# A change to a kernel

A Trainium2 kernel in raw Bass. Each change is traced through the code before it is run; then its result is given, and at the end why.

## The inputs

From the reference program:

~~~python
kernel_name = 'mk_seq_postln_d1_jaxref_r4_444ed0'
_drawn_inputs = setup_inputs
def setup_inputs(seed: int=0):
    np.random.seed(seed)
    _w = jnp.asarray
    def _L0_attn_setup():
        import jax, jax.numpy as jnp
        import numpy as np
        STAGES = 3
        CAUSAL = True
        def sine_positional_encoding(T, D, dtype=jnp.float32):
            pos = jnp.arange(T, dtype=dtype)[:, None]
            i = jnp.arange(D)[None, :]
            angle = pos / jnp.power(jnp.asarray(10000.0, dtype), (2 * (i // 2)).astype(dtype) / D)
            return jnp.where(i % 2 == 0, jnp.sin(angle), jnp.cos(angle))
        key = jax.random.key(seed)
        kX, kWp, kbp, kWf, kbf = jax.random.split(key, 5)
        B, T, D = (4, 1024, 256)
        X = jax.random.normal(kX, (B, T, D), dtype=jnp.float32)
        Wp = jax.random.normal(kWp, (D, (STAGES + 1) * D), dtype=jnp.float32) / np.sqrt(D)
        bp = jnp.zeros(((STAGES + 1) * D,), dtype=jnp.float32)
        Wf = jax.random.normal(kWf, (D, STAGES * D), dtype=jnp.float32) / np.sqrt(D)
        bf = jnp.zeros((STAGES * D,), dtype=jnp.float32)
        return {'X': X, 'Wp': Wp, 'bp': bp, 'Wf': Wf, 'bf': bf}
    _L0_attn_in = _L0_attn_setup()
    def _L0_ffn_setup():
        import jax, jax.numpy as jnp
        import numpy as np
        DIM = 256
        HIDDEN = 768
        SCALE = 1.0 / 127.0
        def _dequant(w_int, dtype):
            return w_int.astype(dtype) * jnp.asarray(SCALE, dtype)
        key = jax.random.key(seed)
        k_x, k_g, k_u, k_d = jax.random.split(key, 4)
        x = jax.random.normal(k_x, (4, 512, DIM), dtype=jnp.float32)
        w_gate = jax.random.randint(k_g, (HIDDEN, DIM), -127, 128, dtype=jnp.int32)
        w_up = jax.random.randint(k_u, (HIDDEN, DIM), -127, 128, dtype=jnp.int32)
        w_down = jax.random.randint(k_d, (DIM, HIDDEN), -127, 128, dtype=jnp.int32)
        return {'x': x, 'w_gate': w_gate, 'w_up': w_up, 'w_down': w_down}
    _L0_ffn_in = _L0_ffn_setup()
    _d = {'L0_attn_X': _L0_attn_in['X'], 'L0_attn_Wp': _L0_attn_in['Wp'], 'L0_attn_bp': _L0_attn_in['bp'], 'L0_attn_Wf': _L0_attn_in['Wf'], 'L0_attn_bf': _L0_attn_in['bf'], 'L0_ffn_w_gate': _L0_ffn_in['w_gate'], 'L0_ffn_w_up': _L0_ffn_in['w_up'], 'L0_ffn_w_down': _L0_ffn_in['w_down']}
    _x0 = _d['L0_attn_X']
    _d['L0_attn_X'] = jax.random.normal(jax.random.fold_in(jax.random.key(seed), 1), (4, 2048, 256), dtype=_x0.dtype)
    del _x0
    return _d
def setup_inputs(seed=0):
    import zlib
    import numpy as np
    out = dict(_drawn_inputs(seed))
    spreads = {'L0_attn_bp': (0.0, 0.1), 'L0_attn_bf': (0.0, 0.1)}
    factors = {}
    for name, (base, spread) in spreads.items():
        noise = np.random.default_rng([zlib.crc32(name.encode()), seed]).standard_normal(out[name].shape)
        drawn = base * np.exp(spread * noise) if base else spread * noise
        out[name] = jnp.asarray(drawn.astype(out[name].dtype))
    for name, factor in factors.items():
        out[name] = (out[name] * factor).astype(out[name].dtype)
    return out
~~~

## The kernel

This version passes the check below. Parts that the changes do not touch are left out, as marked.

~~~python
from contextlib import ExitStack
import numpy as np
import concourse.bass as bass
from concourse import mybir
F32 = mybir.dt.float32
F16 = mybir.dt.float16
I32 = mybir.dt.int32
F32R = mybir.dt.float32r
ALU = mybir.AluOpType
ACT = mybir.ActivationFunctionType
P = 128
NB, T, D = 4, 2048, 256
NS = 3
# ... lines 14 to 19 stand in the diff
QW = CQ * NB
NSUB, CS = 4, 16
TSLOT = 3
XTS = 3
XSS = 4
PBK = 4
KT = D // P
NL = 2 * P
HID = 768
HM = HID // P
# ... lines 30 to 40 stand in the diff
        def sb(name, shape, dt=F32, scope=ctx):
            return scope.enter_context(nc.sbuf_tensor(name, shape, dt))
        def sem(name):
            return ctx.enter_context(nc.semaphore(name))
        def turned(i):
            return i % 2
        def taps(m):
            return slice(0, P) if turned(m // 2) else slice(P - 1, NL - 1)
# ... lines 49 to 55 stand in the diff
        scl = sb("scl", [P, 3], I32)
        iscl = sb("iscl", [P, 3], I32)
# ... lines 58 to 65 left out
        with ExitStack() as ffn:
            sg = sb("sg", [P, 3, NTOK], F32, ffn)
            hf = sb("hf", [P, 3, NTOK], F32, ffn)
            hh = sb("hh", [P, 2, HM, NTOK], F16, ffn)
# ... lines 70 to 81 stand in the diff
            xr = sb("xr", [P, 2, NB, D], F32, ffn)
            wq = sb("wq", [P, 3, 2 * HID], F16, ffn)
            xh = sb("xh", [P, 2, KT, NTOK], F16, ffn)
            xl = sb("xl", [P, 2, KT, NTOK], F16, ffn)
            x1 = sb("x1", [P, 2, NB, D], F32, ffn)
            x1n = sb("x1n", [P, 3, NB, D], F32, ffn)
        xs = sb("xs", [P, XSS, 2, KT, P], F32R)
# ... lines 89 to 94 stand in the diff
        yh1 = sb("yh1", [P, NA, W], F16)
        yl1 = sb("yl1", [P, NA, W], F16)
# ... lines 97 to 105 stand in the diff
        wu = wq[:, 1].rearrange("p (k h) -> p k h", k=KT)
# ... lines 107 to 126 stand in the diff
        f_hi = sem("f_hi")
        f_rows = sem("f_rows")
        f_stored = sem("f_stored")
        wfx_ready = sem("wfx_ready")
        xt_in = [sem(f"xt_in{k}") for k in range(XTS)]
# ... lines 132 to 136 left out
        proj_used = sem("proj_used")
# ... lines 138 to 143 left out
        norm_sum = sem("norm_sum")
# ... lines 145 to 147 left out
        yh_ready = sem("yh_ready")
# ... lines 149 to 163 stand in the diff
        id_in = sem("id_in")
        w_in = [sem(f"w_in{k}") for k in range(2)]
        w_cast = sem("w_cast")
        xr_in = [sem(f"xr_in{k}") for k in range(2)]
        x1_ready = sem("x1_ready")
# ... lines 169 to 189 left out
        xview = X.rearrange("b (a t) d -> t a b d", t=P)
# ... lines 191 to 202 stand in the diff
            return 16 * (m // 2 + 1)
        def add_x(eng, k):
            eng.tensor_tensor(x1[:, k % 2].rearrange("p b (g c) -> p b g c", g=NG),
                              y[:, :, k, :].rearrange("p g (c b) -> p b g c", b=NB),
                              xr[:, k % 2].rearrange("p b (g c) -> p b g c", g=NG), ALU.add).then_inc(x1_ready, 1)
# ... lines 208 to 211 left out
        with nc.Block() as block:
# ... lines 213 to 219 stand in the diff
                    src = bass.AP(tensor=fscr_ap.tensor, offset=(i * D + g * CG + j * CS) * (2 * NL),
                                  ap=[[2, P], [2 * NL, CS], [1, 2 * P]])
                    sp.dma_start(toep[:, slot(s)], src).then_inc(toep_in[slot(s)], 16)
                def load_piece(q):
                    src = bass.AP(tensor=fscr_ap.tensor, offset=q * CQ * (2 * NL), ap=[[2, P], [2 * NL, CQ], [1, 2 * P]])
                    sp.dma_start(toep[:, 0, q % 2 * CQ:(q % 2 + 1) * CQ], src).then_inc(piece_in[q % 2], 16)
# ... lines 226 to 235 stand in the diff
                for m in range(2 * NA):
                    p, a = m // NA, m % NA
                    if m + XTS < 2 * NA:
                        sp.wait_ge(x_lo, NB * (m + 1))
# ... lines 240 to 268 left out
                sp.wait_ge(g_out[1], NA // 2 * 48)
# ... lines 270 to 275 stand in the diff
                            sp.wait_ge(toep_done, 2 * s + 2)
                            load_filter(s + TSLOT)
                        if u < NU - 1:
                            if u < NU - NG:
                                sp.wait_ge(sq_done, NG * NSEG + u * NSEG + 2 * j + 2)
# ... lines 281 to 299 stand in the diff
                for k in range(3):
                    sp.wait_ge(x1_ready, k + 1)
# ... lines 302 to 310 left out
            def _(pe):
                def project(n):
# ... lines 313 to 316 left out
                    for k in range(KT):
                        if n == 0:
                            pe.wait_ge(wp_lo, k + 1)
                        for q, (hx, hw) in enumerate(((0, 0), (0, 1), (1, 0))):
                            mm = pe.matmul(b_proj[n % PBK][:, :], xs[:, n % XSS, hx, k, :],
                                           wps[:, hw, k, p * 512:(p + 1) * 512],
                                           start=(k == 0 and q == 0), stop=(k == KT - 1 and q == 2))
                    mm.then_inc(proj_done, 1)
                def state(u, k):
                    n = u * NE + k
                    e0 = k if turned(u // NG) else NA - 1 - k
# ... lines 328 to 339 stand in the diff
                    s = u * NSUB + q // 2
                    if part == 0:
                        if m < NQ + 2:
                            pe.wait_ge(piece_in[q % 2], (m // 2 + 1) * 16)
# ... lines 344 to 388 stand in the diff
                    if k >= 1:
                        pe.wait_ge(xl_ready, k * KT)
                    for t in range(KT):
                        for b in range(NB):
                            mm = pe.transpose(b_t[t][:, b * P:(b + 1) * P], x1n[:, k % 3, b, t * P:(t + 1) * P], ident[:])
# ... lines 394 to 402 left out
                def gate_part(k, m):
                    if m >= 2 or k >= 1:
                        pe.wait_ge(sg_ready, k * HM + m - 1)
                    ffn_up(k, m, wg, b_g[m % 2]).then_inc(g_done, 1)
# ... lines 407 to 422 left out
                for n in range(NT):
                    project(n)
                    if n == 5:
                        pe.wait_ge(s_wf, 48)
                        for m in range(6):
                            for h in range(2):
# ... lines 429 to 452 stand in the diff
                            state(u, k)
                        if k == 0 and 1 <= u < NU:
                            toeplitz(u, NQ - 1, 1)
                        if u + 1 < NU:
                            if k % 2:
# ... lines 458 to 486 stand in the diff
                for k in range(NA):
# ... lines 488 to 500 left out
            def _(act):
                def split(n):
                    m, b = n // NB, n % NB
                    if b == 0:
# ... lines 505 to 511 stand in the diff
                def first_squares(s):
                    act.wait_ge(proj_used, NB * (2 * s + 2))
                    for g in range(NG):
                        if NG * s + g:
# ... lines 516 to 527 stand in the diff
                        if u >= 2:
                            act.wait_ge(st_done, (u - 1) * NE)
                    if u * NQ + q >= 1:
                        act.wait_ge(yl_ready, u * NQ + q)
                    cols = slice(q * QW, (q + 1) * QW)
                    nc.scalar.activation(b_y[:, :].rearrange("p (a w) -> p a w", w=QW), y[:, u % NG, :, cols], ACT.Copy,
                                         scale=scale(u)).then_inc(ys_ready, 1)
                    nc.scalar.activation(yh[u % 2][:, :, cols], y[:, u % NG, :, cols], ACT.Copy,
                                         scale=scale(u)).then_inc(yh_ready, 1)
                def evacuate(u, q):
                    m = u * NQ + q
# ... lines 539 to 545 stand in the diff
                    nc.scalar.activation(gate[:, 2 * s:2 * s + 2], y[:, u % NG, 2 * s:2 * s + 2], ACT.Square,
                                         accum_out=nrm[:, u % NG, s:s + 1]).then_inc(sq_done, 1)
                def cast(e):
                    act.wait_ge(w_in[e % 2], (e // 2 + 1) * 16)
                    nc.scalar.activation(wq[:, e // 2, e % 2 * HID:(e % 2 + 1) * HID], wi[:, e % 2], ACT.Copy).then_inc(
# ... lines 551 to 578 left out
                for n in range(NT):
                    split(n)
                    if n == 0:
# ... lines 582 to 584 left out
                        act.dma_start(wp[:, :, 512:1024], WP[:, :, 512:1024]).then_inc(wp_in, 16)
                    if n == 6:
# ... lines 587 to 610 stand in the diff
                        h = (n - 42) // 8
# ... lines 612 to 618 stand in the diff
                    if n == 2:
                        first_squares(NSEG - 1)
# ... lines 621 to 625 left out
                high(1, 0)
# ... lines 627 to 637 stand in the diff
                            high(u + 2, 0)
# ... lines 639 to 644 left out
                        if k in (0, 2, 4) and 0 <= u - 1 < NU - NG:
                            square(u - 1, 5 + k // 2)
# ... lines 647 to 657 stand in the diff
                    silu(k, 1)
# ... lines 659 to 675 left out
            def _(dve):
# ... lines 677 to 680 left out
                def collect(n):
# ... lines 682 to 687 left out
                    if p == 0:
# ... lines 689 to 692 left out
                        nc.vector.tensor_tensor(
                            st[:, s, 0].rearrange("p g (c b) -> p (g c) b", b=NB)[:, :, b],
                            src[:, D:2 * D], bp[:, D:2 * D], ALU.add).then_inc(proj_used, 1)
                    else:
                        nc.vector.tensor_tensor(
                            st[:, s].rearrange("p s g (c b) -> p (s g c) b", b=NB)[:, :, b],
# ... lines 699 to 705 stand in the diff
                                            ALU.logical_shift_right).then_inc(ebits_ready, 1)
                    dve.wait_ge(ebits_ready, u + 1)
                    k = u % 3
                    nc.vector.tensor_scalar(scl[:, k:k + 1], ebits[:], -float(1 << 23), float(199 << 23),
                                            ALU.mult, ALU.add)
                    nc.vector.tensor_scalar(iscl[:, k:k + 1], ebits[:], float(1 << 23), float(55 << 23),
# ... lines 712 to 725 stand in the diff
                        dve.wait_ge(toep_out, NQ * (u + 1))
                    dve.wait_ge(r_done, n + 1)
# ... lines 728 to 730 left out
                def low(u, q):
# ... lines 732 to 787 left out
                for n in range(NT):
# ... lines 789 to 791 left out
                    if n == 5:
                        dve.wait_ge(s_wf, 48)
                        for m in range(6):
                            dve.wait_ge(f_done, m // 3 * 3 + 3)
                            nc.vector.tensor_scalar(ftmp[:, m * P:(m + 1) * P], bank[m // 3][:, m % 3 * P:(m % 3 + 1) * P],
                                                    bfc[:, m:m + 1], None, ALU.add).then_inc(f_tmp, 1)
                    if n == 7:
                        for m in range(6):
# ... lines 800 to 805 stand in the diff
                    if n == 5:
                        factors(0)
                    if n == 8:
                        factors(1)
# ... lines 810 to 817 stand in the diff
                            factors(u + 2)
                        if k <= 1 and u >= 1:
# ... lines 820 to 852 stand in the diff
                    product(k, 1)
# ... lines 854 to 865 left out
                sum2(NA - 1)
# ... lines 867 to 879 stand in the diff
                    else:
                        pool.wait_ge(z_done, u * NE + a)
# ... lines 882 to 885 left out
                def add(k):
                    pool.wait_ge(xr_in[k % 2], (k // 2 + 1) * 16)
                    add_x(nc.gpsimd, k)
                def root(slot, count):
                    pool.wait_ge(mean_ready, count)
                    nc.gpsimd.tensor_tensor(rs[:, slot], mv[:, slot, :, 1], epst[:], ALU.add).then_inc(var_ready, 1)
                    nc.gpsimd.tensor_tensor(nb[:, slot], mv[:, slot, :, 0], minus[:], ALU.mult).then_inc(neg_ready, 1)
                    pool.wait_ge(var_ready, count)
                    nc.gpsimd.tensor_tensor(rs[:, slot], rs[:, slot], mhalf[:], ALU.pow).then_inc(root_ready, 1)
                    pool.wait_ge(root_ready, count)
                    pool.wait_ge(neg_ready, count)
                    nc.gpsimd.tensor_tensor(nb[:, slot], nb[:, slot], rs[:, slot], ALU.mult).then_inc(rstd, 1)
                def low_h(k, m):
# ... lines 899 to 924 stand in the diff
                    low_h(k, 0)
# ... lines 926 to 940 left out
def tables():
    k = np.arange(P)
# ... lines 943 to 968 stand in the diff
    arrays = {
        "XT": X.reshape(NB, NA, P, KT, P).transpose(4, 3, 1, 0, 2),
        "X": X,
        "WP": np.asarray(L0_attn_Wp)[:, cols].reshape(KT, P, (NS + 1) * D).transpose(1, 0, 2),
        "BP": np.asarray(L0_attn_bp)[cols],
# ... lines 974 to 980 stand in the diff
        "WDT": np.asarray(L0_ffn_w_down).T.reshape(HM, P, D).transpose(1, 0, 2),
# ... lines 982 to 991 left out
~~~

## The check

Each version is built for the chip and then run in the instruction-level simulator with its race detector on. The run must end, and the outputs must be finite and agree with the reference within bounds. A version can fail by a data race, a semaphore race, a deadlock, NaN or inf, wrong values, a read of memory that it has not written, or a refusal by the build. The simulator fills memory that was never written with NaN and refuses most reads of bytes that still belong to an earlier tile.

## Change 1, to the kernel above

~~~diff
--- before.py
+++ after.py
@@ -14,6 +14,8 @@
 NA = T // P
 NG, CG = 4, 64
 W = NB * CG
+KEEP = 47
+NF = P // 2
 NU = NS * NG
 NE = NA - 1
 NQ, CQ = 8, 8
@@ -30,11 +32,10 @@
 NTOK = NB * P
 NSEG = 8
 EPS = 1e-5
-BSC = 2.0 ** -3
 XS = 2.0 ** 10
 HS = 2.0 ** -2
 QS = 1.0 / 127.0
-def program(nc, XT, X, WP, BP, WF, BFC, BFR, POSR, EF, EI, STEP, SEL, ONES, IDENT, WGT, WUT, WDT, OUT):
+def program(nc, XT, X, WP, BP, WF, BFC, BFR, POSR, CM, CB, EF, EI, ONES, IDENT, WGT, WUT, WDT, OUT):
     fscr_ap = nc.dram_tensor("filter_rows", [NS * D, NL * 2], F16).ap()
     gate_ap = nc.dram_tensor("gates", [NS, NA, P, NG * W], F32).ap()
     with ExitStack() as ctx:
@@ -49,7 +50,6 @@
         bank = [ctx.enter_context(nc.psum_tensor(f"bank{i}", [P, 512], F32)) for i in range(8)]
         y = sb("y", [P, NG, NA, W])
         ones = sb("ones", [P, P])
-        pb = sb("pb", [P, 2, W], F16)
         nrm = sb("nrm", [P, NG, NSEG])
         total = sb("total", [P, 1])
         ebits = sb("ebits", [P, 1], I32)
@@ -70,12 +70,12 @@
             hl = sb("hl", [P, 2, HM, NTOK], F16, ffn)
             zz = sb("zz", [P, NB, D], F32, ffn)
             oo = sb("oo", [P, 2, NB, D], F32, ffn)
-        ef = sb("ef", [P, NA, 4, P], F16)
+        ef = sb("ef", [P, NA, 2, P], F16)
         ei = sb("ei", [P, 2, T])
-        step = sb("step", [P, NE, P], F16)
-        sel = sb("sel", [P, NA, P], F16)
-        wfx = sb("wfx", [P, NU, 2, 2, CG])
-        bfr = sb("bfr", [P // 2, NS * D])
+        wfx = sb("wfx", [P, NU, 2, CG])
+        bfr = sb("bfr", [P, NS * D])
+        prod = sb("prod", [P, 3, 2, W])
+        xt = sb("xt", [P, XTS, KT, NB, P])
         with ExitStack() as ffn:
             ident = sb("ident", [P, P], F32, ffn)
             wi = sb("wi", [P, 2, HID], I32, ffn)
@@ -89,6 +89,10 @@
         bp = sb("bp", [P, (NS + 1) * D])
         posr = sb("posr", [P, 2, 2, P])
         bfc = sb("bfc", [P, NS * D // P])
+        cb = sb("cb", [P, 4])
+        cm = sb("cm", [P, 2, 2, P])
+        wf = sb("wf", [P, 2, NS * D])
+        spare = sb("spare", [P, 512])
         yh0 = sb("yh0", [P, NA, W], F16)
         yl0 = sb("yl0", [P, NA, W], F16)
         toep = sb("toep", [P, TSLOT, CS, 2 * P], F16)
@@ -97,9 +101,6 @@
         with nc.sbuf_tensor("wps", [P, 2, KT, (NS + 1) * D], F32R) as wps:
             pass
         gate = sb("gate", [P, NA, W])
-        prod = sb("prod", [P, 2, 2, 2, W])
-        gz = sb("gz", [P, 3, 2, W])
-        pv = sb("pv", [P // 2, W])
         yh, yl = (yh0, yh1), (yl0, yl1)
         junk = yl1[:, 0:NA // NSEG]
         wg = wq[:, 0].rearrange("p (k h) -> p k h", k=KT)
@@ -107,20 +108,18 @@
         wd = wq[:, 2].rearrange("p (k h) -> p k h", k=HM)
         wp = toep[:, 0].rearrange("p c l -> p (c l)").bitcast(F32).rearrange("p (k e) -> p k e", k=KT)
         st = toep[:, 1:3].rearrange("p u c l -> p (u c l)").bitcast(F32).rearrange("p (n s g w) -> p n s g w", n=2, s=2, g=NG)
-        xt = [v.rearrange("p (k b t) -> p k b t", k=KT, b=NB) for v in (
-            prod[:, 0].rearrange("p r j w -> p (r j w)"), prod[:, 1].rearrange("p r j w -> p (r j w)"),
-            gz[:, 0:2].rearrange("p n j w -> p (n j w)"))]
-        wf = yh0[:].rearrange("p a w -> p (a w)").bitcast(F32)[:, 0:2 * NS * D].rearrange("p (h e) -> p h e", h=2)
         frow = yl0[:].rearrange("p a w -> p (a w)")[:, 0:NS * D // P * NL * 2].rearrange("p (m l h) -> p m l h", h=2, l=NL)
         ftmp = yh1[:].rearrange("p a w -> p (a w)").bitcast(F32)[:, 0:NS * D]
-        b_toep, b_state, b_copy, b_out, b_y, b_pre = bank[0], bank[1], bank[2:4], bank[4:6], bank[6], bank[7]
+        b_state, b_out, b_y, b_norm = bank[1], bank[4:6], bank[6], bank[7]
         b_proj = bank[2:6]
-        b_t, b_g, b_u, b_d = (bank[0], bank[6]), (bank[7], bank[2]), (bank[1], bank[3]), (bank[4], bank[5])
+        b_t, b_g, b_u, b_d = (bank[0], bank[6]), (bank[7], bank[2]), (bank[3], bank[1]), (bank[4], bank[5])
         s_wf = sem("s_wf")
         wp_in = sem("wp_in")
         bp_in = sem("bp_in")
         s_tab = sem("s_tab")
         s_ones = sem("s_ones")
+        s_cm = sem("s_cm")
+        c_done = sem("c_done")
         f_done = sem("f_done")
         f_zero = sem("f_zero")
         f_tmp = sem("f_tmp")
@@ -149,15 +148,8 @@
         yl_ready = sem("yl_ready")
         toep_done = sem("toep_done")
         toep_out = sem("toep_out")
-        pre_done = sem("pre_done")
-        pv_ready = sem("pv_ready")
-        pb_zero = sem("pb_zero")
-        pb_hi = sem("pb_hi")
-        pb_ready = sem("pb_ready")
         st_done = sem("st_done")
-        st_copied = sem("st_copied")
         mult_done = sem("mult_done")
-        gz_ready = sem("gz_ready")
         r_done = sem("r_done")
         z_done = sem("z_done")
         gated = sem("gated")
@@ -191,12 +183,15 @@
         oview = OUT.rearrange("b (a t) d -> t a b d", t=P)
         w_src = [w[:, h * n:(h + 1) * n] for w, n in ((WGT, 1), (WUT, 1), (WDT, HM // 2)) for h in range(2)]
         NT = NA * NB
+        c_bank = (bank[6], bank[7], bank[1])
         def scale(u):
             return scl[:, u % 3:u % 3 + 1].bitcast(F32)
         def unscale(u):
             return iscl[:, u % 3:u % 3 + 1].bitcast(F32)
         def slot(s):
             return (s - NSUB) % TSLOT
+        def b_toep(u, q):
+            return bank[2] if u and q % 2 else bank[0]
         def loads(s):
             return 16 * ((s - NSUB - 1) // TSLOT + 1)
         def staged(m):
@@ -213,7 +208,7 @@
             @block.sync
             def _(sp):
                 def load_x(m):
-                    sp.dma_start(xt[m % XTS], XT[:, :, m % NA]).then_inc(xt_in[m % XTS], 16)
+                    sp.dma_start(xt[:, m % XTS], XT[:, :, m % NA]).then_inc(xt_in[m % XTS], 16)
                 def load_filter(s):
                     u, j = s // NSUB, s % NSUB
                     i, g = u // NG, u % NG
@@ -226,10 +221,15 @@
                 def load_gate(u, q):
                     sp.dma_start(gate[:, 4 * q:4 * q + 4], gate_ap[u // NG, 4 * q:4 * q + 4, :, u % NG * W:(u % NG + 1) * W]
                                  .rearrange("a p w -> p a w")).then_inc(gate_in[q], 16)
+                def load_rows(k):
+                    sp.dma_start(xr[:, k % 2], xview[:, k]).then_inc(xr_in[k % 2], 16)
+                def load_weights(e):
+                    sp.dma_start(wi[:, e % 2].rearrange("p (k h) -> p k h", k=w_src[e].shape[1]), w_src[e]).then_inc(
+                        w_in[e % 2], 16)
                 load_x(0)
                 sp.wait_ge(wp_in, 16)
                 load_x(1)
-                sp.dma_start(wf, WF).then_inc(s_wf, 16)
+                sp.dma_start(wf[:], WF).then_inc(s_wf, 16)
                 sp.dma_start(posr[:], POSR).then_inc(s_wf, 16)
                 sp.dma_start(bfc[:], BFC).then_inc(s_wf, 16)
                 load_x(2)
@@ -270,6 +270,12 @@
                 load_filter(NSUB + 2)
                 load_gate(0, 3)
                 for u in range(NU):
+                    if u == NU - 2:
+                        load_rows(0)
+                        load_weights(0)
+                        load_weights(1)
+                        load_rows(1)
+                        sp.dma_start(ident[:], IDENT).then_inc(id_in, 16)
                     for j in range(4):
                         s = NSUB * (u + 1) + j
                         if s + TSLOT < NU * NSUB:
@@ -281,19 +287,9 @@
                             else:
                                 sp.wait_ge(gated, u * NA + 4 * j + 4)
                             load_gate(u + 1, j)
-                def load_rows(k):
-                    sp.dma_start(xr[:, k % 2], xview[:, k]).then_inc(xr_in[k % 2], 16)
-                def load_weights(e):
-                    sp.dma_start(wi[:, e % 2].rearrange("p (k h) -> p k h", k=w_src[e].shape[1]), w_src[e]).then_inc(
-                        w_in[e % 2], 16)
                 def store(k):
                     sp.wait_ge(oo_ready, k * NB + NB + 1)
                     sp.dma_start(oview[:, k], oo[:, k % 2]).then_inc(out_done[k % 2], 16)
-                load_rows(0)
-                load_weights(0)
-                load_weights(1)
-                load_rows(1)
-                sp.dma_start(ident[:], IDENT).then_inc(id_in, 16)
                 for e in range(2, 6):
                     sp.wait_ge(w_cast, e - 1)
                     load_weights(e)
@@ -328,12 +324,10 @@
                     if k == 0:
                         pe.wait_ge(yl_ready, NQ * (u + 1))
                     if n >= 1:
-                        pe.wait_ge(st_copied, n)
-                    for q, (e, v) in enumerate(((0, yh), (0, yl), (2, yh))):
-                        for h in range(2):
-                            mm = pe.matmul(b_state[:, h * W:(h + 1) * W], ef[:, e0, e + h, :], v[u % 2][:, k, :],
-                                           start=(k == 0 and q == 0 and h == 0),
-                                           stop=(k == NE - 1 and q == 2), skip_group_check=True)
+                        pe.wait_ge(mult_done, n)
+                    for q, (e, v) in enumerate(((0, yh), (0, yl), (1, yh))):
+                        mm = pe.matmul(b_state[:, 0:W], ef[:, e0, e, :], v[u % 2][:, k, :],
+                                       start=(k == 0 and q == 0), stop=(k == NE - 1 and q == 2), skip_group_check=True)
                     mm.then_inc(st_done, 1)
                 def toeplitz(u, q, part):
                     m = u * NQ + q
@@ -344,45 +338,32 @@
                         elif q % 2 == 0:
                             pe.wait_ge(toep_in[slot(s)], loads(s))
                         pe.wait_ge(yl_ready, m + 1)
+                        if m == NQ + 1:
+                            pe.wait_ge(proj_used, 2 * NT)
                         if m >= 1:
-                            pe.wait_ge(toep_out, m)
+                            pe.wait_ge(toep_out, m if m <= NQ else m - 1)
                     for c in range(part * CQ // 2, (part + 1) * CQ // 2):
                         lag = toep[:, slot(s) if u else 0, q % 2 * CQ + c, :].rearrange("p (t h) -> p h t", h=2)
                         cols = slice((q * CQ + c) * NB, (q * CQ + c + 1) * NB)
-                        dst = b_toep[:, c * 64:(c + 1) * 64]
+                        dst = b_toep(u, q)[:, c * 64:(c + 1) * 64]
                         pe.matmul(dst, lag[:, 0], yh[u % 2][:, :, cols], start=True, stop=False)
                         pe.matmul(dst, lag[:, 0], yl[u % 2][:, :, cols], start=False, stop=False)
                         mm = pe.matmul(dst, lag[:, 1], yh[u % 2][:, :, cols], start=False, stop=True)
                     if part == 1:
                         mm.then_inc(toep_done, 1)
-                def prefix(u, p, chunks):
-                    pe.wait_ge(yl_ready, u * NQ + 2 * p + 2)
-                    if p == 0 and u >= 1:
-                        pe.wait_ge(pv_ready, u)
-                    cols = slice(p * W // 4, (p + 1) * W // 4)
-                    for a in chunks:
-                        for v in (yh, yl):
-                            mm = pe.matmul(b_pre[:, cols], step[:, a, :], v[u % 2][:, a, cols],
-                                           start=(a == 0 and v is yh), stop=(a == NE - 1 and v is yl))
-                    if p == 3 and a == NE - 1:
-                        mm.then_inc(pre_done, 1)
                 def norm(u):
                     pe.wait_ge(sq_done, NG * NSEG if u < NG else NG * NSEG + (u - NG + 1) * NSEG)
-                    pe.matmul(b_pre[:, W:W + NSEG], ones[:], nrm[:, u % NG, :],
+                    pe.matmul(b_norm[:, 0:NSEG], ones[:], nrm[:, u % NG, :],
                               start=True, stop=True).then_inc(norm_done, 1)
                 def readout(u, a):
                     n = u * NE + a - 1
                     e0 = NA - 1 - a if turned(u // NG) else a
-                    dst = b_out[n % 2][:, 0:W]
                     if n >= 2:
                         pe.wait_ge(z_done, n - 1)
-                    if a == 1:
-                        pe.wait_ge(pb_ready, u + 1)
-                    pe.matmul(dst, sel[:, a, :], pb[:, u % 2, :], start=True, stop=False)
-                    pe.wait_ge(gz_ready, n + 1)
+                    pe.wait_ge(mult_done, n + 1)
                     for h in range(2):
-                        mm = pe.matmul(dst, ei[:, h, e0 * P:(e0 + 1) * P], gz[:, n % 3, h, :],
-                                       start=False, stop=(h == 1))
+                        mm = pe.matmul(b_out[n % 2][:, 0:W], ei[:, h, e0 * P:(e0 + 1) * P], prod[:, n % 3, h, :],
+                                       start=(h == 0), stop=(h == 1))
                     mm.then_inc(r_done, 1)
                 def transposes(k):
                     pe.wait_ge(x1n_ready, k * NB + NB)
@@ -429,24 +410,29 @@
                                 mm = pe.matmul(bank[m // 3][:, m % 3 * P:(m % 3 + 1) * P], wf[:, h, m * P:(m + 1) * P],
                                                posr[:, turned(m // 2), h, :], start=(h == 0), stop=(h == 1))
                             mm.then_inc(f_done, 1)
+                    if 14 <= n < 14 + NS:
+                        i = n - 14
+                        pe.wait_ge(s_cm, 48)
+                        pe.wait_ge(f_tmp, 6)
+                        for r in range(2):
+                            for h in range(2):
+                                mm = pe.matmul(c_bank[i][:, r * D:(r + 1) * D], cm[:, h, r, :], wf[:, h, i * D:(i + 1) * D],
+                                               start=(h == 0), stop=(h == 1))
+                        mm.then_inc(c_done, 1)
                 pe.wait_ge(wp_lo, 3)
                 pe.wait_ge(s_ones, 16)
-                pe.wait_ge(s_tab, 112)
+                pe.wait_ge(s_tab, 64)
+                pe.wait_ge(wfx_ready, 2 * NS)
                 for n in range(NT):
                     project(NT + n)
                     if n == 5:
                         norm(0)
-                        pe.wait_ge(f_tmp, 6)
                     if n == 8:
                         pe.wait_ge(norm_sum, 1)
                         norm(1)
                     if n % 6 == 4 and 1 <= n // 6 <= NQ:
                         toeplitz(0, n // 6 - 1, 0)
                         toeplitz(0, n // 6 - 1, 1)
-                    if n % 12 == 4 and 1 <= n // 12 <= 4:
-                        if n == 16:
-                            pe.wait_ge(norm_sum, 2)
-                        prefix(0, n // 12 - 1, range(NE))
                 for u in range(NU + 1):
                     for k in range(NA):
                         if u < NU and k < NE:
@@ -458,29 +444,23 @@
                                 toeplitz(u + 1, k // 2, 0)
                             elif k:
                                 toeplitz(u + 1, k // 2 - 1, 1)
-                            if k == 3 and u + 2 < NU:
-                                pe.wait_ge(norm_sum, u + 3)
-                            if k == NA - 1:
-                                prefix(u + 1, 3, range(NE))
-                            elif k >= 3:
-                                prefix(u + 1, (k - 3) // 4, range((k - 3) % 4 * 4, min((k - 3) % 4 * 4 + 4, NE)))
                         if k == 1 and u + 2 < NU:
-                            pe.wait_ge(pv_ready, u + 1)
+                            pe.wait_ge(norm_sum, u + 2)
                             norm(u + 2)
-                        if k == 9 and u == NU - 1:
+                        if k == 11 and u == NU - 1:
                             pe.wait_ge(id_in, 16)
+                            pe.wait_ge(toep_out, NU * NQ)
                             transposes(0)
-                        if k == 13 and u == NU - 1:
+                        if k == 14 and u == NU - 1:
                             pe.wait_ge(w_cast, 6)
-                            pe.wait_ge(pv_ready, NU)
+                            pe.wait_ge(norm_sum, NU)
                             gate_part(0, 0)
                         if k >= 2 and u < NU:
                             readout(u, k - 1)
                         if k == NA - 1 and u == NU - 1:
-                            pe.wait_ge(st_copied, NU * NE)
                             up_part(0, 0)
+                            gate_part(0, 1)
                             pe.wait_ge(mult_done, NU * NE)
-                            gate_part(0, 1)
                             up_part(0, 1)
                         if k == 0 and u >= 1:
                             readout(u - 1, NA - 1)
@@ -505,7 +485,7 @@
                         act.wait_ge(xt_in[m % XTS], (m // XTS + 1) * 16)
                     if n >= XSS:
                         act.wait_ge(proj_done, n - XSS + 1)
-                    src = xt[m % XTS][:, :, b, ::-1] if n < NT else xt[m % XTS][:, :, b, :]
+                    src = xt[:, m % XTS][:, :, b, ::-1] if n < NT else xt[:, m % XTS][:, :, b, :]
                     nc.scalar.activation(xs[:, n % XSS, 0], src, ACT.Copy).then_inc(x_hi, 1)
                 def weights(ks, cols):
                     nc.scalar.activation(wps[:, 0, ks, cols], wp[:, ks, cols], ACT.Copy).then_inc(wp_hi, 1)
@@ -516,12 +496,6 @@
                             act.wait_ge(sq_done, NG * s + g)
                         nc.scalar.activation(junk, y[:, g, 2 * s:2 * s + 2, :], ACT.Square,
                                              accum_out=nrm[:, g, s:s + 1]).then_inc(sq_done, 1)
-                def copy(u, k):
-                    n = u * NE + k
-                    act.wait_ge(st_done, n + 1)
-                    if n >= 2:
-                        act.wait_ge(mult_done, n - 1)
-                    nc.scalar.copy(b_copy[n % 2][:, :], b_state[:, :]).then_inc(st_copied, 1)
                 def high(u, q):
                     if q == 0:
                         act.wait_ge(scale_ready, u + 1)
@@ -539,7 +513,7 @@
                     act.wait_ge(toep_done, m + 1)
                     nc.scalar.activation(
                         y[:, u % NG, :, q * QW:(q + 1) * QW].rearrange("p a (c b) -> p c a b", b=NB),
-                        b_toep[:, :].rearrange("p (c a b) -> p c a b", c=CQ, b=NB), ACT.Copy,
+                        b_toep(u, q)[:, :].rearrange("p (c a b) -> p c a b", c=CQ, b=NB), ACT.Copy,
                         scale=unscale(u)).then_inc(toep_out, 1)
                 def square(u, s):
                     act.wait_ge(gated, u * NA + 2 * s + 2)
@@ -587,24 +561,15 @@
                         act.wait_ge(wp_in, 32)
                         weights(slice(0, 2), slice(512, 1024))
                         act.dma_start(ones[:], ONES).then_inc(s_ones, 16)
-                        act.dma_start(bfr[:], BFR.partition_broadcast(P // 2)).then_inc(s_tab, 16)
+                        act.dma_start(bfr[:], BFR.partition_broadcast(P)).then_inc(s_cm, 16)
+                        act.dma_start(cb[:], CB).then_inc(s_cm, 16)
+                        act.dma_start(cm[:], CM).then_inc(s_cm, 16)
                     if n == 8:
                         act.wait_ge(f_zero, 1)
                         for m in range(6):
                             act.wait_ge(f_tmp, m + 1)
                             nc.scalar.activation(frow[:, m, taps(m), 0], ftmp[:, m * P:(m + 1) * P],
                                                  ACT.Copy).then_inc(f_hi, 1)
-                    if n == 12:
-                        for i in range(NS):
-                            sign_a = -1.0 if turned(i) else 1.0
-                            for r, j, h, sign in ((0, 0, 0, sign_a), (0, 1, 1, 1.0), (1, 0, 1, -1.0), (1, 1, 0, sign_a)):
-                                nc.scalar.activation(
-                                    wfx[:, i * NG:(i + 1) * NG, r, j, :],
-                                    wf[:, h, i * D:(i + 1) * D].rearrange("p (u c) -> p u c", c=CG),
-                                    ACT.Copy, scale=sign).then_inc(wfx_ready, 1)
-                    if n == 18:
-                        act.dma_start(step[:], STEP).then_inc(s_tab, 16)
-                        act.dma_start(sel[:], SEL).then_inc(s_tab, 16)
                     if n in (26, 34):
                         act.dma_start(ef[:, (n - 26):(n - 18)], EF[:, (n - 26):(n - 18)]).then_inc(s_tab, 16)
                     if n in (42, 50):
@@ -612,7 +577,7 @@
                         act.dma_start(ei[:, h], EI[:, h]).then_inc(s_tab, 16)
                     if n % 8 == 7 and n >= 15:
                         first_squares(n // 8 - 1)
-                act.wait_ge(wfx_ready, 12)
+                act.wait_ge(wfx_ready, 2 * NS)
                 act.wait_ge(f_done, 6)
                 for n in range(NT):
                     split(NT + n)
@@ -627,11 +592,6 @@
                 act.wait_ge(proj_used, 2 * NT)
                 for u in range(NU + 1):
                     for k in range(NA):
-                        if u < NU and k < NE:
-                            copy(u, k)
-                        if k == 0 and u < NU:
-                            act.wait_ge(pv_ready, u + 1)
-                            nc.scalar.activation(pb[0:64, u % 2], pv[:], ACT.Copy).then_inc(pb_hi, 1)
                         if k % 2 and k < NA - 1 and u + 1 < NU:
                             high(u + 1, (k + 1) // 2)
                         if k == NA - 1 and u + 2 < NU:
@@ -647,11 +607,11 @@
                         if u == NU - 1:
                             if 1 <= k <= 6:
                                 cast(k - 1)
-                            if k == 8:
+                            if k == 9:
                                 norm1(0, range(NB))
-                            if k == 10:
+                            if k == 11:
                                 split_x(0)
-                            if k == 12:
+                            if k == 13:
                                 norm1(1, range(NB))
                 for k in range(NA):
                     silu(k, 0)
@@ -699,7 +659,7 @@
                             src[:, :], bp[:, 2 * D:4 * D], ALU.add).then_inc(proj_used, 1)
                 def factors(u):
                     dve.wait_ge(norm_done, u + 1)
-                    nc.vector.tensor_reduce(total[:], b_pre[:, W:W + NSEG], mybir.AxisListType.X,
+                    nc.vector.tensor_reduce(total[:], b_norm[:, 0:NSEG], mybir.AxisListType.X,
                                             ALU.add).then_inc(norm_sum, 1)
                     dve.wait_ge(norm_sum, u + 1)
                     nc.vector.tensor_scalar(ebits[:], total[:].bitcast(I32), 24, None,
@@ -712,14 +672,25 @@
                                             ALU.mult, ALU.add).then_inc(scale_ready, 1)
                 def multiply(u, k):
                     n = u * NE + k
-                    dve.wait_ge(st_copied, n + 1)
-                    if n >= 2:
-                        dve.wait_ge(gz_ready, n - 1)
+                    dve.wait_ge(st_done, n + 1)
+                    if n >= 3:
+                        dve.wait_ge(r_done, n - 2)
                     nc.vector.tensor_tensor(
-                        prod[:, n % 2].rearrange("p r j (c b) -> p r j c b", b=NB),
-                        b_copy[n % 2][:, :].rearrange("p (r c b) -> p r c b", r=2, b=NB).unsqueeze(2).broadcast_to(
-                            [P, 2, 2, CG, NB]),
-                        wfx[:, u].unsqueeze(4).broadcast_to([P, 2, 2, CG, NB]), ALU.mult).then_inc(mult_done, 1)
+                        prod[:, n % 3].rearrange("p r (c b) -> p r c b", b=NB),
+                        b_state[:, 0:W].rearrange("p (c b) -> p c b", b=NB).unsqueeze(1).broadcast_to([P, 2, CG, NB]),
+                        wfx[:, u].unsqueeze(3).broadcast_to([P, 2, CG, NB]), ALU.mult).then_inc(mult_done, 1)
+                def coefficients(i):
+                    dve.wait_ge(c_done, i + 1)
+                    if i == 0:
+                        dve.wait_ge(s_cm, 48)
+                    for r in range(2):
+                        sign = r == 1 and turned(i)
+                        nc.vector.scalar_tensor_tensor(
+                            out=wfx[:, i * NG:(i + 1) * NG, r, :],
+                            in0=bfr[:, i * D:(i + 1) * D].rearrange("p (g c) -> p g c", c=CG),
+                            scalar=cb[:, 2 * turned(i) + r:2 * turned(i) + r + 1],
+                            in1=c_bank[i][:, r * D:(r + 1) * D].rearrange("p (g c) -> p g c", c=CG),
+                            op0=ALU.mult, op1=ALU.subtract if sign else ALU.add).then_inc(wfx_ready, 1)
                 def gather(u, a):
                     n = u * NE + a - 1
                     if a == 1:
@@ -800,6 +771,8 @@
                             dve.wait_ge(f_hi, m + 1)
                             nc.vector.tensor_tensor(frow[:, m, taps(m), 1], ftmp[:, m * P:(m + 1) * P],
                                                     frow[:, m, taps(m), 0], ALU.subtract).then_inc(f_rows, 1)
+                    if 16 <= n < 16 + NS:
+                        coefficients(n - 16)
                 dve.wait_ge(f_stored, 16)
                 for n in range(NT):
                     collect(NT + n)
@@ -810,8 +783,7 @@
                     if n % 6 == 2 and 1 <= n // 6 <= NQ:
                         low(0, n // 6 - 1)
                 dve.wait_ge(x_lo, 2 * NT)
-                dve.wait_ge(wfx_ready, 12)
-                dve.wait_ge(pb_zero, 1)
+                dve.wait_ge(wfx_ready, 2 * NS)
                 for u in range(NU + 1):
                     for k in range(NA):
                         if k == 2 and u + 2 < NU:
@@ -820,33 +792,14 @@
                             gather(u - 1, NA - 2 + k)
                         if k >= 3 and u < NU:
                             gather(u, k - 2)
-                        if k == 1 and u < NU:
-                            dve.wait_ge(pb_hi, u + 1)
-                            nc.vector.tensor_tensor(pb[32:64, u % 2], pv[32:64, :], pb[32:64, u % 2],
-                                                    ALU.subtract).then_inc(pb_ready, 1)
-                        if k == 0 and u < NU:
-                            i, g = u // NG, u % NG
-                            dve.wait_ge(pre_done, u + 1)
-                            if u == 0:
-                                dve.wait_ge(s_tab, 112)
-                            nc.vector.scalar_tensor_tensor(
-                                out=pv[:].rearrange("p (c b) -> p c b", b=NB),
-                                in0=b_pre[0:64, 0:W].rearrange("p (c b) -> p c b", b=NB), scalar=BSC,
-                                in1=bfr[:, i * D + g * CG:i * D + (g + 1) * CG].unsqueeze(2).broadcast_to(
-                                    [P // 2, CG, NB]), op0=ALU.mult, op1=ALU.mult).then_inc(pv_ready, 1)
+                        if u < NU and k < NE:
+                            multiply(u, k)
                         if k % 2 == 0 and u + 1 < NU:
                             low(u + 1, k // 2)
-                        if u < NU and k < NE:
-                            multiply(u, k)
                         if u == NU - 1:
-                            if k in (5, 8):
-                                t = (k - 5) // 3
-                                dve.wait_ge(xr_in[t], 16)
-                                dve.wait_ge(gated, u * NA + t + 1)
-                                add_x(nc.vector, t)
                             if k in (6, 9):
                                 stats1((k - 6) // 3, (k - 6) // 3 + 1)
-                            if k == 11:
+                            if k == 13:
                                 low_x(0)
                 for k in range(NA):
                     product(k, 0)
@@ -867,13 +820,6 @@
                 stats2(NA - 1, 2 * NA)
             @block.gpsimd
             def _(pool):
-                def combine(u, k):
-                    n = u * NE + k
-                    pool.wait_ge(mult_done, n + 1)
-                    if n >= 3:
-                        pool.wait_ge(r_done, n - 2)
-                    nc.gpsimd.tensor_tensor(gz[:, n % 3], prod[:, n % 2, 0], prod[:, n % 2, 1],
-                                            ALU.add).then_inc(gz_ready, 1)
                 def apply(u, a):
                     if a == 0:
                         pool.wait_ge(toep_out, NQ * (u + 1))
@@ -899,26 +845,26 @@
                     pool.wait_ge(hh_ready, k * HM + m + 1)
                     nc.gpsimd.tensor_tensor(hl[:, k % 2, m, :], hf[:, m % 3, :], hh[:, k % 2, m, :],
                                             ALU.subtract).then_inc(hl_ready, 1)
-                nc.gpsimd.memset(pb[:], 0.0).then_inc(pb_zero, 1)
                 pool.wait_ge(const_ready, 1)
                 for n in range(2 * NT):
                     m, b = n // NB, n % NB
-                    src = xt[m % XTS][:, :, b, ::-1] if n < NT else xt[m % XTS][:, :, b, :]
+                    src = xt[:, m % XTS][:, :, b, ::-1] if n < NT else xt[:, m % XTS][:, :, b, :]
                     pool.wait_ge(x_hi, n + 1)
                     nc.gpsimd.tensor_tensor(xs[:, n % XSS, 1], src, xs[:, n % XSS, 0].bitcast(F32),
                                             ALU.subtract).then_inc(x_lo, 1)
                 first_applied = ([], [], [], [0], [1], [2], [3, 4], [5], [6], [7, 8]) + tuple([k - 1] for k in range(10, NA))
                 for u in range(NU + 1):
                     for k in range(NA):
-                        if u < NU and k < NE:
-                            combine(u, k)
                         if k == 0 and u >= 1:
                             apply(u - 1, NA - 1)
                         for a in first_applied[k] if u == 0 else [k - 1]:
                             if u < NU and a >= 0:
                                 apply(u, a)
-                        if u == NU - 1 and k in (7, 10):
-                            root(0, (k - 7) // 3 + 1)
+                        if u == NU - 1 and k in (4, 7):
+                            pool.wait_ge(gated, u * NA + (k - 4) // 3 + 1)
+                            add((k - 4) // 3)
+                        if u == NU - 1 and k in (8, 11):
+                            root(0, (k - 8) // 3 + 1)
                 pool.wait_ge(x1n_ready, NB)
                 add(2)
                 for k in range(NA):
@@ -943,26 +889,32 @@
     period = np.power(np.float32(10000.0), (2 * k).astype(np.float32) / np.float32(D)).astype(np.float32)
     t = np.arange(T)
     lag_angle = (t[:P, None].astype(np.float32) / period[None, :]).astype(np.float32).astype(np.float64)
-    angle = (t[:, None] - (T - 1) / 2) / period[None, :].astype(np.float64)
+    posr = np.stack([np.sin(lag_angle).T, np.cos(lag_angle).T], 1).astype(np.float32)
+    rate = 1 / period.astype(np.float64)
+    n = NF - KEEP
+    even, cheb = (2 * np.arange(n)[::-1] + 1) / (2 * n - 1), np.cos(np.pi * (2 * np.arange(n) + 1) / (4 * n))
+    rate_new = np.concatenate([rate[:KEEP], 0.93 * rate[KEEP - 1] * (0.7 * even + 0.3 * cheb / cheb[0])])
+    old, new = np.outer(t, rate), np.outer(t, rate_new)
+    span = np.concatenate([np.cos(new), np.sin(new)], 1)
+    given = np.concatenate([np.sin(old), np.cos(old), np.ones((T, 1))], 1)
+    mix = np.linalg.lstsq(span, given, rcond=None)[0]
+    mc, ms = mix[:NF], mix[NF:]
+    both = np.stack([np.concatenate([mc, mc]), np.concatenate([ms, ms])], 0)
+    cm = both[:, :, :2 * P].reshape(2, P, 2, P).transpose(3, 2, 0, 1).astype(np.float32)
+    cb = np.stack([both[0, :, -1], both[1, :, -1], both[0, :, -1], -both[1, :, -1]], 1).astype(np.float32)
+    angle = np.outer(t - (T - 1) / 2, rate_new)
     sin, cos = np.sin(angle), np.cos(angle)
-    posr = np.stack([np.sin(lag_angle).T, np.cos(lag_angle).T], 1).astype(np.float32)
-    high = [x.astype(np.float16) for x in (cos, sin)]
-    low = [(x - h.astype(np.float64)).astype(np.float16) for x, h in zip((cos, sin), high)]
-    ef = np.stack(high + low, 0).reshape(4, NA, P, P).transpose(2, 1, 0, 3)
-    ei = np.stack([sin.T, cos.T], 1).astype(np.float32)
-    row = np.arange(P)
-    step = np.zeros((P, NE, P), np.float16)
-    sel = np.zeros((P, NA, P), np.float16)
-    for a in range(NA):
-        if a < NE:
-            step[:, a, (row < P // 2) & (row % 32 < NA) & (row % 32 > a)] = 1
-        sel[[a, 32 + a], a, :] = 1 / BSC
-    return np.stack([posr, posr[:, :, ::-1]], 1), np.ascontiguousarray(ef), ei, step, sel
+    osc = np.concatenate([cos, sin], 1)
+    high = osc.astype(np.float16)
+    low = (osc - high.astype(np.float64)).astype(np.float16)
+    ef = np.stack([high, low], 0).reshape(2, NA, P, P).transpose(2, 1, 0, 3)
+    ei = np.stack([np.concatenate([cos, -sin], 1).T, np.concatenate([sin, cos], 1).T], 1).astype(np.float32)
+    return np.stack([posr, posr[:, :, ::-1]], 1), cm, cb, np.ascontiguousarray(ef), ei
 def kernel(L0_attn_X, L0_attn_Wp, L0_attn_bp, L0_attn_Wf, L0_attn_bf, L0_ffn_w_gate, L0_ffn_w_up, L0_ffn_w_down):
     import concourse.bacc as bacc
     from concourse.bass_utils import run_bass_kernel_spmd
     X = np.asarray(L0_attn_X)
-    posr, ef, ei, step, sel = tables()
+    posr, cm, cb, ef, ei = tables()
     wf = np.asarray(L0_attn_Wf)
     bf = np.asarray(L0_attn_bf)
     cols = np.concatenate([np.arange(i * D, (i + 1) * D) for i in (0, 2, 1, 3)])
@@ -974,7 +926,7 @@
         "WF": np.stack([wf[0::2], wf[1::2]], 1),
         "BFC": bf.reshape(NS * D // P, P).T,
         "BFR": bf,
-        "POSR": posr, "EF": ef, "EI": ei, "STEP": step, "SEL": sel,
+        "POSR": posr, "CM": cm, "CB": cb, "EF": ef, "EI": ei,
         "ONES": np.ones((P, P), np.float32), "IDENT": np.eye(P, dtype=np.float32),
         "WGT": np.asarray(L0_ffn_w_gate).T.reshape(KT, P, HID).transpose(1, 0, 2),
         "WUT": np.asarray(L0_ffn_w_up).T.reshape(KT, P, HID).transpose(1, 0, 2),
~~~

### Trace

1. Hunks, in order.
 - Constants: KEEP=47 and NF=64 added, BSC dropped. Program inputs CM, CB replace STEP, SEL.
 - SBUF: pb, step, sel, gz, pv removed. ef goes from 4 to 2 planes, wfx and prod are reshaped, bfr has 128 partitions. xt and wf become own buffers; cb, cm, spare are new.
 - PSUM: state in bank 1 only, norm in bank 7, b_u=(3,1), c_bank=(6,7,1), b_toep is bank 0 or 2.
 - Semaphores: s_cm, c_done added; pre_done, pv_ready, pb_*, st_copied, gz_ready removed.
 - SP: row, weight and ident loads move to u==NU-2.
 - PE: state, toeplitz, norm, readout, coefficient matmuls, tail waits.
 - ACT: copy and wfx writes removed, norm1/split_x moved later.
 - DVE: coefficients added; multiply reads bank 1 and precedes low; add_x moves to Pool.
 - Pool: combine removed, add at k=4,7, root at 8,11.
 - tables(): 64 frequencies by least squares.

2. Coefficient phase. PE at n=14,15,16 writes banks 6, 7, 1. Is bank 1 free? The filter matmuls used banks 0 and 1, and `pe.wait_ge(f_tmp, 6)` covers DVE's reads. cm, cb, bfr arrive as three DMAs, 48 on s_cm, the value both waiters use. DVE runs `coefficients(n - 16)` at n=16..18; two increments for each of three stages give 6 = 2*NS. PE waits for that 6 before norm(0) writes bank 7, and ACT waits for it before the second pass. The r=0 group is complete when r=1 starts in the same bank, so clearing written-bits loses nothing. Each scalar_tensor_tensor has one PSUM input, in1, which is legal.

3. Tables loaded. ef at n=26,34 and ei at n=42,50 give 4*16=64, equal to `s_tab, 64`. EF is [128,16,2,128], matching ef. XT[:, :, m] is [128,2,4,128], matching xt[:, slot].

4. Toeplitz double bank. m=8 uses bank 0 and waits toep_out 8, so m=7 is out. m=9 uses bank 2, a projection bank, closed by `proj_used, 2 * NT`. m=10 returns to bank 0 and needs m=8 evacuated: count 9=m-1. m=16 follows m=14 and needs 15. The last, m=95, bank 2, follows m=93 and needs 94. evacuate reads from the same b_toep(u, q).

5. State and product ring. state n waits mult_done n, so bank 1 was read. multiply n waits r_done n-2, hence readout n-3 is complete and slot n%3 free. readout n waits mult_done n+1 for its operand, and z_done n-1 for bank n%2. At n=0: multiply has no slot wait, and prod no longer aliases xt. At n=15 (u=1,k=0) it needs readout 12, which is (0,13), issued at PE k=14. At n=179, readout 176 is (11,12), issued at k=13.

6. First readouts write banks 4 and 5, which held projections 126 and 127. Is DVE's last collect ordered before them? No explicit proj_used wait that covers it precedes k=2 on PE. The readout waits for mult_done, raised by a DVE instruction issued after every collect. The Trainium skill, in "TensorE: Matmul & The Clock Gate", gives VectorE a strict FIFO queue. This is a WAR on completed PSUM reads, so the later completion covers it.

7. Cycle check for the ring. DVE k: gather(u,k-2), multiply(u,k), low(u+1,k//2). gather needs the readout from PE k-1; multiply needs state from the start of PE k; PE k's readout needs multiply(u,k-2). At the wrap, gather(u-1,15) at DVE k=1 needs the readout at PE k=0, which waits for gather (u-1,13) and multiply(u-1,14), both earlier on DVE. PE's toeplitz at odd k needs low at DVE k-1. No cycle.

8. Norm. norm(u+2) waits norm_sum u+2, so factors(u+1) has read bank 7. factors(u+2) overwrites scl slot (u-1)%3; DVE already passed gather(u-1,1), which required toep_out NQ*u. Closed. yh reuse at u+2 waits st_done (u+1)*NE, and PE completes matmuls in order, so toeplitz reads are included.

9. First FFN overlay, bytes from its base. ef 0-8192, ei to 24576, wfx to 30720, bfr to 33792, prod to 39936, xt to 52224. The overlay ends at 49152. sg 0-6144 lies in ef; silu needs the gate product issued after state(11,14). hf reaches ei, but DVE's product follows gather(11,15), so all readouts are done. hh, hl, zz and oo follow that product.

10. Second overlay. xs ends 8192, bp 12288, posr 14336; bfc, cb and cm reach about 16448, wf 22592, spare 24640, yh0 32832, yl0 41024, then toep. The early SP loads touch ident, wi and xr, to 14848: all dead setup data by u=10, and SP has passed toep_done waits well after it. wq is cast at u=11, k=1..6, ending at 24064, inside spare, before yh0. x1, 32256-40448, meets yh0/yl0; u=11 uses yh1/yl1, and Pool at k=4 has passed apply(11,3), hence states of u=10. x1n slot 0 is in yl0's tail and toep; ACT writes it at k=9, after the toeplitz work. These overlays close too.

11. Tail cycle. Pool k=4 add(0) needs gather(11,3), DVE k=5; stats at DVE k=6 follow. Pool k=8 root needs gather(11,7), DVE k=9, before ACT k=9 norm1, before PE k=11 transposes. split_x at ACT 11, low_x at DVE 13, gate_part at PE 14. The second row: Pool 7 after DVE 8, stats DVE 9, root Pool 11 after DVE 12, norm1 ACT 13. All go forward. The bodies of stats1 and low_x are left out.

12. Tail banks. Transposes use 0 and 6: toep_out 96 and the earlier yl_ready close them. Gate 0 in bank 7: norm_sum 12. Up 0 in bank 3: proj_used was waited at m=9. Gate 1 in bank 2: toep_out 96. Up 1 in bank 1: `mult_done, NU * NE`.

13. Space: removals and shrinkage total more than cb, cm, wf, xt and spare add, so no total is needed.

14. Values. Unturned: y rows and state block are both reversed, so ef gives A=sum cos(ws)y and B=-sum sin(ws)y about the centre. h=0: C(cos t A - sin t B)=sum C cos w(t-s). h=1: S(sin t A + cos t B)=sum S sin w(t-s). Turned: the output index is reversed, the second term flips, and the code negates S: `ALU.subtract` with cb column 3 = -S. The cm reshape (r,j,h,k) transposed to (k,h,r,j) matches wf's h=0 sine, h=1 cosine. The bias is the ones column, in cb.

15. Is 64 frequencies enough? The first 47 rates are exact. Rates below about 0.034 over 2048 samples need some 22 dimensions plus a margin; 17 new rates give 34. Spacing of roughly 0.002 against 0.003 resolution keeps coefficients moderate. The residual should be small, though it cannot be evaluated here.

16. Weighing: no ordering, space or sign fault is found. The riskiest new access is DVE's direct read of bank 1, closed by `pe.wait_ge(mult_done, n)` and `dve.wait_ge(st_done, n + 1)`. Remaining doubt lies in step 6 and in the fit's accuracy. The forecast is a pass.

Verdict before the run: it passes the check (chance of passing: 84 in 100).

### Result

The version passed the check. It also gave the right result on a Trainium2 chip.

## Why change 1 passed

A near version failed with a data race:

~~~text
RaceCondition: Single-core race (core 0)
READ(y) without proper synchronization with prior op WRITE(y) which is Pool instruction #310, but this READ is only synchronized with Pool instructions through #297.
Prior Instruction I-12896 :  PL TensorTensor wait:S[gate_in0]>=192 out=[dt.float32@y_set+12288:[[16384, 128], [1, 256]]] in=[dt.float32@y_set+12288:[[16384, 128], [1, 256]], dt.float32@gate_set:[[4096, 128], [1, 256]]] op=AluOpType.mult  update:S[gated]++1
[cut]
~~~

From that version to this one:

~~~diff
--- before.py
+++ after.py
@@ -862,4 +862,5 @@
                                 apply(u, a)
                         if u == NU - 1 and k in (4, 7):
+                            pool.wait_ge(gated, u * NA + (k - 4) // 3 + 1)
                             add((k - 4) // 3)
                         if u == NU - 1 and k in (8, 11):
~~~

The change moves `add_x` from DVE to Pool. There it reads `y[:, :, k, :]`, whose newest block the same engine wrote in `apply`. For add(0), `pool.wait_ge(gated, u * NA + (k - 4) // 3 + 1)` with u=11, k=4 waits for 11*16+1 = 177, so apply(11,0) is complete. At k=7 it waits for 178, covering apply(11,1).

The near version lacks only that line. Its message names a Pool write at y element 12288. One group holds 16*256 = 4096 elements, so this is group 3, block 0; with u=11 it is likely apply(11,0). The unnamed read is likely add(0). Pool was known complete only through #297, while the write is #310. The rule comes from the message: earlier issue on Pool does not order the read. In the old kernel `dve.wait_ge(gated, u * NA + t + 1)` protected it.

The GPSIMD page requires a wait when a different core wrote the partitions. Here both operands appear to start at partition 0, so each core likely reads its own partitions. The checker is stricter than that page's stated case. The near version on a chip: not run.

The trace in hindsight. The forecast was right. The forecast rested on steps 4, 5, 7 and 12, whose counts hold: 9, 15 and 94 for toep_out, and readouts 12 and 176 for the product ring. Step 11 follows add(0) through "gather(11,3), DVE k=5" but never asks what orders its read of y after apply(11,0), and never quotes the added `gated` wait. That was the risk closest to failure; step 16 names bank 1 instead. The pass settles step 6's bank 4 and 5 reuse for the simulator. The correct chip result settles step 15's fit, an estimate, for the inputs run. Step 11 also leaned on the left-out bodies of stats1 and low_x.

To carry over. When an operation moves to the engine that produced its input, carry its completion wait along and recount it: this checker does not accept Pool issue order as ordering a later Pool read.
